# A change to a kernel

A Trainium2 kernel in raw Bass. Each change is traced through the code before it is run; then its result is given, and at the end why.

## The inputs

From the reference program:

~~~python
kernel_name = 'mk_cond_seq_d2_seqx_r4_29a394'
~~~

The reference program's inputs, by name, type and shape:

~~~text
x: float32 [16, 256, 256]
cond_2048: float32 [16, 512]
mask_BxSx1_fk1: float32 [16, 256, 1]
mask_BxS_ik0: int32 [16, 256]
L0_cond_ln_w: float32 [256]
L0_cond_ln_b: float32 [256]
L0_cond_Wq: float32 [256, 256]
L0_cond_bq: float32 [256]
L0_cond_Wk: float32 [256, 256]
L0_cond_bk: float32 [256]
L0_cond_Wv: float32 [256, 256]
L0_cond_bv: float32 [256]
L0_cond_W_emb: float32 [512, 512]
L0_cond_b_emb: float32 [512]
L0_cond_ln2_w: float32 [256]
L0_cond_ln2_b: float32 [256]
L0_cond_W_out: float32 [256, 256]
L0_cond_b_out: float32 [256]
L1_cond_norm_scale: float32 [256]
L1_cond_norm_bias: float32 [256]
L1_cond_Wq: float32 [256, 256]
L1_cond_bq: float32 [256]
L1_cond_Wk: float32 [256, 256]
L1_cond_bk: float32 [256]
L1_cond_Wv: float32 [256, 256]
L1_cond_bv: float32 [256]
L1_cond_film_emb_W: float32 [512, 512]
L1_cond_film_emb_b: float32 [512]
L1_cond_film_norm_scale: float32 [256]
L1_cond_film_norm_bias: float32 [256]
L1_cond_film_out_W: float32 [256, 256]
L1_cond_film_out_b: float32 [256]
~~~

## The kernel

This version passes the check below. Parts that the changes do not touch are left out, as marked.

~~~python
from contextlib import ExitStack
import concourse.bass as bass
from concourse import mybir
P = 128
ACT = mybir.ActivationFunctionType
ALU = mybir.AluOpType
F32 = mybir.dt.float32
F16 = mybir.dt.float16
I32 = mybir.dt.int32
AX_X = mybir.AxisListType.X
EPS = 1e-5
Z_SCALE = 256.0
W_SCALE = 64.0
G_SCALE = 64.0
QKV_SCALE = Z_SCALE * W_SCALE
G = 32
OUT_SCALE = G_SCALE * W_SCALE * 2.0
# ... lines 18 to 21 left out
class Item:
    def __init__(self, index, sequences, layers):
        self.index = index
        self.parity = index % 2
# ... lines 26 to 28 left out
        self.first_two = index < 2
        self.starts_layer = index % sequences == 0
def two_layers(nc, x, cond_t, mask0_row, mask1_row, mask0_col, mask1_col, identity, indicators,
               columns, rows, w_in, w_emb, w_out, out):
    B, S, D = x.shape
    L = w_in.shape[0]
    TE = w_emb.shape[1]
    T, C, EC = S // P, D // P, TE // P
    DH = (32, 16)
    HEADS = [D // d for d in DH]
    HC = [P // d for d in DH]
# ... lines 40 to 48 stand in the diff
    x_dram = x.rearrange("b (t p) f -> p b t f", p=P)
    out_dram = out.rearrange("b (t p) f -> p b t f", p=P)
    mask_dram = nc.dram_tensor("mask_rows", (L, B, S), F32, kind="Internal").ap()
    film_dram = nc.dram_tensor("film_rows", (L, 4 * B, P), F32, kind="Internal").ap()
    ctx = ExitStack()
    with ctx:
        def sb(name, shape, dt=F32):
            return ctx.enter_context(nc.sbuf_tensor(name, shape, dt))
        def pair(name, shape, dt=F32):
            return [sb(f"{name}{i}", shape, dt) for i in range(2)]
        def bank(name, banks=1):
            return ctx.enter_context(nc.psum_tensor(name, [P, banks * BANK], F32))
        def sem(name):
            return ctx.enter_context(nc.semaphore(name))
        x_all = sb("x_all", [P, B * N])
        ident = sb("ident", [P, P])
        head_ind = sb("head_ind", [P, sum(HC)])
        block_mask = [None, sb("block_mask1", [P, P])]
        col = sb("col", [P, L * COLUMNS])
        w_raw = [sb(f"w_raw{l}", [P, C * W]) for l in range(L)]
        wo_raw = [sb(f"wo_raw{l}", [P, C * D]) for l in range(L)]
        bo = 2 * D
        wemb = [sb(f"wemb{l}", [P, EC * 2 * D]) for l in range(L)]
        row_b = [sb(f"row_b{l}", [P, 3 * D]) for l in range(L)]
        w_hi = [sb(f"w_hi{l}", [P, C * W], F16) for l in range(L)]
        w_lo = [sb(f"w_lo{l}", [P, C * W], F16) for l in range(L)]
        lnw = [sb(f"lnw{l}", [P, C]) for l in range(L)]
        wo_hi = [sb(f"wo_hi{l}", [P, C * D], F16) for l in range(L)]
# ... lines 77 to 83 stand in the diff
        cond_tanh_half = sb("cond_tanh_half", [P, EC * B])
        film = [sb(f"film{l}", [P, 4 * B]) for l in range(L)]
        film_col = [sb(f"film_col{l}", [P, 4 * B]) for l in range(L)]
        film_row = [sb(f"film_row{l}", [4 * B, P]) for l in range(L)]
        v_mask = [sb(f"v_mask{l}", [P, B * T]) for l in range(L)]
        m0c = sb("m0c", [P, B * T])
        m1c = sb("m1c", [P, B * T], I32)
        m0r = sb("m0r", [B, S])
        m1r = sb("m1r", [B, S], I32)
        m_add = [sb(f"m_add{l}", [B, S]) for l in range(L)]
        neg_half = sb("neg_half", [P, T])
        z_plus = sb("z_plus", [P, 1])
# ... lines 96 to 102 stand in the diff
        k_neg, k_neg_max, k_sum = pair("k_neg", [P, C * S]), pair("k_neg_max", [P, C]), pair("k_sum", [P, C])
        ek, ek_row = pair("ek", [P, C * S]), pair("ek_row", [P, N])
        q_max, q_sub, eq = pair("q_max", [P, T * 16]), pair("q_sub", [P, N]), pair("eq", [P, N])
        eq_t, v = pair("eq_t", [P, C * S]), pair("v", [P, N])
        k_rsum, k_mask = pair("k_rsum", [P, C]), pair("k_mask", [P, C * HC[0]])
        att_e = [pair(f"att_e{l}_", [P, HEADS[l] * (DH[l] + 1)]) for l in range(L)]
        y_rsum, y_n = pair("y_rsum", [P, T * 16]), pair("y_n", [P, N])
        y_stats, y_mv, y_rstd = pair("y_stats", [P, T * 6]), pair("y_mv", [P, T * 3]), pair("y_rstd", [P, T])
        film_ab, y_z, h_half = pair("film_ab", [P, 2 * D]), pair("y_z", [P, N]), pair("h_half", [P, N])
        h = pair("h", [P, N])
        g_hi, g_lo = pair("g_hi", [P, N], F16), pair("g_lo", [P, N], F16)
        gt_hi, gt_lo = pair("gt_hi", [P, N], F16), pair("gt_lo", [P, N], F16)
        ps_k = bank("ps_k")
        ps_qv = bank("ps_qv", T)
        ps_eo = bank("ps_eo")
# ... lines 118 to 120 left out
        k_weight_row, qv_weight_row, film_sums = ps_y[:, 0:D], ps_y[:, BANK:2 * BANK], ps_y[:, 0:4 * B]
        film_part_rows = ps_y[:, BANK:BANK + 2 * D]
# ... lines 123 to 128 stand in the diff
        m_row_in = [sem(f"m_row_in{i}") for i in range(2)]
        mask_rows_made, mask_rows_out = sem("mask_rows_made"), sem("mask_rows_out")
        fold_ready, k_rows_done, qv_rows_done = map(sem, ("fold_ready", "k_rows_done", "qv_rows_done"))
        wk_full, wk_high, qv_row_made, wqv_full, wqv_high = map(
            sem, ("wk_full", "wk_high", "qv_row_made", "wqv_full", "wqv_high"))
        wk_ready = [sem(f"wk_ready{l}") for l in range(L)]
        wqv_ready = [sem(f"wqv_ready{l}") for l in range(L)]
        wo_hi_made, wo_ready = map(sem, ("wo_hi_made", "wo_ready"))
        film_parts_done, film_parts_in, part_sum_made = map(sem, ("film_parts_done", "film_parts_in", "part_sum_made"))
        film_done, film_made, film_mixed, film_col_ready = map(
            sem, ("film_done", "film_made", "film_mixed", "film_col_ready"))
        film_turned_done, film_row_ready = map(sem, ("film_turned_done", "film_row_ready"))
        film_out = [sem(f"film_out{l}") for l in range(L)]
# ... lines 142 to 149 stand in the diff
        gt_hi_in = [sem(f"gt_hi_in{i}") for i in range(2)]
        gt_lo_in = [sem(f"gt_lo_in{i}") for i in range(2)]
        k_done, k_neg_ready, ek_ready = map(sem, ("k_done", "k_neg_ready", "ek_ready"))
        qv_done = [sem(f"qv{t}_done") for t in range(T)]
        v_ready = [sem(f"v{t}_ready") for t in range(T)]
        q_max_ready, q_sub_ready, eq_ready = map(sem, ("q_max_ready", "q_sub_ready", "eq_ready"))
        eqt_done, ekr_done, ek_row_ready, eq_t_ready = map(sem, ("eqt_done", "ekr_done", "ek_row_ready", "eq_t_ready"))
        k_rsum_ready, k_mask_ready, ek_scaled, att_done, att_e_ready = map(
# ... lines 158 to 165 stand in the diff
        block = ctx.enter_context(nc.Block())
        def item(front, back):
            return Item(front - back, B, L)
        def at(j):
            return Item(j, B, L)
        def do(operation, a, *rest):
            if a.exists:
                operation(a, *rest)
        def part(tile, i, width=D):
            return tile[:, i * width:(i + 1) * width]
        def scaled(j):
# ... lines 177 to 182 stand in the diff
                                        film_ab[p][:, 0:D].unsqueeze(1).to_broadcast([P, T, D]), ALU.mult)
        def film_shift_of(a, engine):
            p = a.parity
            return engine.tensor_tensor(by_token(h[p][:, :]), by_token(h_half[p][:, :]),
                                        film_ab[p][:, D:2 * D].unsqueeze(1).to_broadcast([P, T, D]), ALU.add)
        def out_bank(a):
            return ps_k[:, :] if a.index in ASIDE else ps_eo[:, :]
# ... lines 190 to 194 left out
        def _(sp):
            def load(tile, source, sem):
                sp.dma_start(tile, source).then_inc(sem, 16)
            def load_columns(first, n, sem):
                load(w_raw[0][:, :].rearrange("p (c n) -> p c n", c=C)[:, :, first:first + n],
                     w_in[0].rearrange("(c p) n -> p c n", p=P)[:, :, first:first + n], sem)
            load(col[:, :], columns, col_in)
            load(m0r[:, :], mask0_row, mask_in)
# ... lines 203 to 209 stand in the diff
                    sp.dma_start(mask_dram[l], m_add[l][:, :]).then_inc(mask_rows_out, 16)
            def store_film_rows(l):
                sp.wait_ge(film_row_ready, l + 1)
                sp.dma_start(film_dram[l], film_row[l][:, :]).then_inc(film_out[l], 16)
            def film_rows_of(a):
# ... lines 215 to 217 left out
                if not a.first_two:
                    sp.wait_ge(*shifted(j - 2))
                rows_of_item = film_dram[a.layer, 4 * a.sequence:4 * a.sequence + 4].rearrange("k p -> (k p)")
                sp.dma_start(film_ab[p][:, :], rows_of_item.partition_broadcast(P)).then_inc(film_ab_in[p], 16)
            def mask_row(a):
                j, p = a.index, a.parity
                if j == 0:
                    sp.wait_ge(mask_rows_out, 16 * L)
                if not a.first_two:
                    sp.wait_ge(k_neg_ready, j - 1)
                sp.dma_start(m_row[p][:, :], mask_dram[a.layer, a.sequence].partition_broadcast(P)).then_inc(m_row_in[p], 16)
            def turned_z_free(a):
                if not a.first_two:
# ... lines 231 to 318 left out
        def _(act):
            def load(tile, source, sem):
                act.dma_start(tile, source).then_inc(sem, 16)
            def load_chunked(tile, source, chunks, sem):
                load(tile[:, :].rearrange("p (c n) -> p c n", c=chunks), source.rearrange("(c p) n -> p c n", p=P), sem)
# ... lines 324 to 335 left out
            act.wait_ge(consts_made, 1)
# ... lines 337 to 359 left out
            def k_weights_high(l):
                for c in range(C):
                    act.wait_ge(wk_full, C * l + c + 1)
                    w = slice(c * W, c * W + D)
                    nc.scalar.activation(w_hi[l][:, w], w_raw[l][:, w], ACT.Copy).then_inc(wk_high, 1)
            def qv_weights_high(l):
                for c in range(C):
                    act.wait_ge(wqv_full, C * l + c + 1)
                    w = slice(c * W + D, (c + 1) * W)
                    nc.scalar.activation(w_hi[l][:, w], w_raw[l][:, w], ACT.Copy).then_inc(wqv_high, 1)
            def out_weights_high(l):
                act.wait_ge(wo_in[l], 16)
                nc.scalar.activation(wo_hi[l][:, :], wo_raw[l][:, :], ACT.Copy, scale=W_SCALE).then_inc(wo_hi_made, 1)
# ... lines 373 to 380 left out
            def x_normalise(a):
                j, p = a.index, a.parity
                act.wait_ge(x_shift_ready, j + 1)
# ... lines 384 to 388 left out
                last.then_inc(z_ready, 1)
            def z_high(a):
                j, p = a.index, a.parity
                act.wait_ge(z_ready, j + 1)
# ... lines 393 to 413 left out
            def exp_k_turned(a):
# ... lines 415 to 418 left out
                nc.scalar.activation(ek_row[p][:, :], ps_eo[:, :], ACT.Copy).then_inc(ek_row_ready, 1)
# ... lines 420 to 570 left out
        def _(pool):
            pool.wait_ge(consts_made, 1)
            def indicators_in_place():
                pool.wait_ge(const_in, 32)
                first = 0
                for l in range(L):
# ... lines 577 to 582 left out
            def k_weights_low(l):
                for c in range(C):
                    pool.wait_ge(wk_high, C * l + c + 1)
                    w = slice(c * W, c * W + D)
                    last = pool.tensor_tensor(w_lo[l][:, w], w_raw[l][:, w], w_hi[l][:, w], ALU.subtract)
                last.then_inc(wk_ready[l], 1)
            def qv_weights_low(l):
                for c in range(C):
                    pool.wait_ge(wqv_high, C * l + c + 1)
                    w = slice(c * W + D, (c + 1) * W)
# ... lines 593 to 606 stand in the diff
            def y_power(a):
                j, p = a.index, a.parity
                pool.wait_ge(y_ve_ready, j + 1)
                if not a.first_two:
                    pool.wait_ge(y_z_ready, j - 1)
                pool.tensor_tensor(y_rstd[p][:, :], y_ve[p][:, :], neg_half[:, :], ALU.pow).then_inc(y_rstd_ready, 1)
            def k_scaled_heads(a):
                if a.layer == 0:
# ... lines 615 to 618 left out
                    if not a.first_two:
                        pool.wait_ge(att_e_ready, j - 1)
                    for c in range(C):
                        last = pool.tensor_scalar(part(k_mask[p], c, HC[0]), head_ind[:, 0:HC[0]], k_rsum[p][:, c:c + 1], 1.0,
                                                  ALU.mult, ALU.mult)
# ... lines 624 to 635 stand in the diff
                    j, p = a.index, a.parity
                    pool.wait_ge(y_z_ready, j + 1)
                    pool.wait_ge(film_ab_in[p], 8 * (j - p) + 16)
                    if not a.first_two:
                        pool.wait_ge(*shifted(j - 2))
                    film_scale_of(a, pool).then_inc(h_half_ready, 1)
            def film_shift(a):
                if a.index < SHIFT_ON_DVE:
                    j, p = a.index, a.parity
                    pool.wait_ge(h_half_ready, j + 1)
                    if not a.first_two:
                        pool.wait_ge(g_ready, j - 1)
                    film_shift_of(a, pool).then_inc(h_ready, 1)
            def add_out_bias(a):
                j, p = a.index, a.parity
                if a.starts_layer:
                    pool.wait_ge(rows_in[a.layer], 16)
                pool.wait_ge(z_ready, j + 1)
                pool.tensor_tensor(by_token(sequence_of(a)), by_token(sequence_of(a)),
# ... lines 655 to 668 stand in the diff
                add_out_bias(at(2))
                x_variance(at(4))
                x_power(at(4))
                k_scaled_heads(at(0))
                x_variance(at(5))
# ... lines 674 to 682 left out
                x_variance(at(6))
            def step(s):
# ... lines 685 to 695 left out
                do(x_variance, item(s, 0))
# ... lines 697 to 722 left out
        @block.vector
        def _(dve):
# ... lines 725 to 730 stand in the diff
                vec.memset(neg_half[:, :], -0.5).then_inc(consts_made, 1)
            def mask_rows():
                dve.wait_ge(mask_in, 32)
                vec.tensor_scalar(m_add[0][:, :], m0r[:, :], -1.0, MASK0 * QKV_SCALE, ALU.add, ALU.mult)\
                   .then_inc(mask_rows_made, 1)
                vec.tensor_scalar(m_add[1][:, :], m1r[:, :], 1.0, -MASK1, ALU.is_equal, ALU.mult)\
# ... lines 737 to 742 left out
            def value_masks():
                dve.wait_ge(cond_in, 48)
                vec.tensor_scalar(v_mask[0][:, :], m0c[:, :], 1.0 / QKV_SCALE, None, ALU.mult)
                last = vec.tensor_scalar(v_mask[1][:, :], m1c[:, :], 1.0, 1.0 / QKV_SCALE, ALU.not_equal, ALU.mult)
                last.then_inc(vmask_made, 1)
            def fold_columns(l):
                dve.wait_ge(col_in, 16)
                base = COLUMNS * l
                vec.tensor_scalar(lnw[l][:, :], col[:, base:base + C], W_SCALE, None, ALU.mult)
                for c in range(C):
                    w, b, bk = (col[:, base + i * C + c:base + i * C + c + 1] for i in range(3))
                    vec.tensor_scalar(part(kb[l], c, P), bk.to_broadcast([P, P]), W_SCALE / D, None, ALU.mult)
                    last = vec.tensor_scalar(part(fold[l], c, P), b.to_broadcast([P, P]), w, W_SCALE / D,
                                             ALU.subtract, ALU.mult)
                last.then_inc(fold_ready, 1)
            def full_weights(l, first, n, row, full):
                for c in range(C):
                    w = w_raw[l][:, c * W + first:c * W + first + n]
                    vec.scalar_tensor_tensor(w, w, lnw[l][:, c:c + 1], row, ALU.mult, ALU.add).then_inc(full, 1)
            def k_weights(l):
                dve.wait_ge(k_rows_done, l + 1)
                dve.wait_ge(fold_ready, l + 1)
                full_weights(l, 0, D, k_weight_row, wk_full)
            def k_weights_low(l):
# ... lines 767 to 787 stand in the diff
                vec.scalar_tensor_tensor(wo_lo[l][:, :], wo_raw[l][:, :], W_SCALE, wo_hi[l][:, :],
                                         ALU.mult, ALU.subtract).then_inc(wo_ready, 1)
            def silu_cond():
                dve.wait_ge(cond_tanh, 1)
                cond_of = cond_s[:, :].rearrange("p (c b) -> p c b", c=EC)[:, :, 0:B]
                vec.scalar_tensor_tensor(cond_of, cond_tanh_half[:, :].rearrange("p (c b) -> p c b", c=EC), 1.0,
                                         cond[:, :].rearrange("p (c b) -> p c b", c=EC), ALU.add, ALU.mult).then_inc(cond_silu, 1)
            def sum_of_parts():
                dve.wait_ge(const_in, 32)
                vec.tensor_reduce(part_sum[:, :], ident[:, :].rearrange("p (c b) -> p b c", c=EC)[:, 0:B, :], AX_X, ALU.add)\
                   .then_inc(part_sum_made, 1)
            def film_columns(l):
# ... lines 800 to 803 left out
                vec.scalar_tensor_tensor(by_chunk(film[l][:, :]), by_chunk(film_sums), 0.5, column(6, 2 * C),
                                         ALU.mult, ALU.add).then_inc(film_made, 1)
# ... lines 806 to 808 left out
                vec.scalar_tensor_tensor(it[:, 0:C, :], scale, 1.0, column(10, C), ALU.add, ALU.mult)
                vec.scalar_tensor_tensor(it[:, C:2 * C, :], scale, 1.0, column(12, C), ALU.add, ALU.mult).then_inc(film_mixed, 1)
                dve.wait_ge(film_mixed, l + 1)
                vec.tensor_tensor(it[:, C:2 * C, :], it[:, C:2 * C, :], shift, ALU.add).then_inc(film_col_ready, 1)
            def x_statistics(a):
                j, p = a.index, a.parity
                if j in dict(X_GROUPS):
                    dve.wait_ge(x_in[[first for first, _ in X_GROUPS].index(j)], 16)
                if a.layer == 1:
                    dve.wait_ge(x_new, j - B + 1)
                if not a.first_two:
                    dve.wait_ge(x_stats_ready, j - 1)
                for t in range(T):
                    last = vec.bn_stats(x_stats[p][:, 6 * t:6 * t + 6], part(sequence_of(a), t))
                last.then_inc(x_bn, 1)
            def x_aggregate(a):
                j, p = a.index, a.parity
                dve.wait_ge(x_bn, j + 1)
                if not a.first_two:
                    dve.wait_ge(x_shift_ready, j - 1)
# ... lines 829 to 834 stand in the diff
                if not a.first_two:
                    dve.wait_ge(z_ready, j - 1)
                vec.scalar_tensor_tensor(x_shift[p][:, :], x_mv[p][:, 0:2 * T:2], -1.0, x_rstd[p][:, :], ALU.mult, ALU.mult)                   .then_inc(x_shift_ready, 1)
            def z_low(a):
                j, p = a.index, a.parity
                dve.wait_ge(z_hi_ready, j + 1)
                if not a.first_two:
                    dve.wait_ge(zt_lo_in[p], 8 * (j - p))
                vec.scalar_tensor_tensor(z_lo[p][:, :], z[p][:, :], Z_SCALE, z_hi[p][:, :], ALU.add, ALU.subtract)\
                   .then_inc(z_lo_ready, 1)
            def k_shift(a):
# ... lines 846 to 848 left out
                if not a.first_two:
                    dve.wait_ge(ek_ready, j - 1)
                for c in range(C):
                    last = vec.tensor_tensor_reduce(out=part(k_neg[p], c), in0=part(ps_k, c), in1=m_row[p][:, :],
                                                    scale=-1.0 / QKV_SCALE, scalar=BIG, op0=ALU.add, op1=ALU.min,
                                                    accum_out=k_neg_max[p][:, c:c + 1])
                last.then_inc(k_neg_ready, 1)
            def k_sums(a):
# ... lines 857 to 860 left out
                if not a.first_two:
# ... lines 862 to 869 left out
            def q_maximum(a):
                q, q_m = q_views(a)
                if not a.first_two:
# ... lines 873 to 876 left out
                vec.tensor_reduce(q_m, q, AX_X, ALU.max).then_inc(q_max_ready, 1)
# ... lines 878 to 886 left out
            def att_scale(a):
# ... lines 888 to 897 left out
                if l == 0:
                    mask = k_mask[p][:, :].rearrange("p (c h) -> p c h", c=C)
                    vec.tensor_tensor(scaled[:, :, :, 0, :], strips.to_broadcast([P, C, HC[l], DH[l]]),
                                      mask.unsqueeze(3).to_broadcast([P, C, HC[l], DH[l]]), ALU.mult).then_inc(att_e_ready, 1)
                else:
                    mask = block_mask[l][:, :].rearrange("p (u h d) -> p u h d", u=P // G, d=DH[l])
                    for c in range(C):
                        last = vec.tensor_tensor(scaled[:, c], strips[:, c].unsqueeze(1).to_broadcast([P, P // G, G // DH[l], DH[l]]),
                                                 mask, ALU.mult)
# ... lines 907 to 913 left out
            def y_sums(a):
                _, sums, r = y_views(a)
                if not a.first_two:
# ... lines 917 to 919 left out
            def y_divide(a):
                j, p, l = a.index, a.parity, a.layer
                y, _, r = y_views(a)
                dve.wait_ge(y_rsum_ready, j + 1)
                if not a.first_two:
                    dve.wait_ge(y_bn, j - 1)
                    dve.wait_ge(y_z_ready, j - 1)
                vec.tensor_tensor(y_n[p][:, :].rearrange("p (t h d) -> p t h d", t=T, d=DH[l]), y,
                                  r.unsqueeze(3).to_broadcast([P, T, HEADS[l], DH[l]]), ALU.mult).then_inc(y_n_ready, 1)
            def y_statistics(a):
                j, p = a.index, a.parity
                dve.wait_ge(y_n_ready, j + 1)
                if not a.first_two:
                    dve.wait_ge(y_stats_ready, j - 1)
                for t in range(T):
                    last = vec.bn_stats(y_stats[p][:, 6 * t:6 * t + 6], part(y_n[p], t))
                last.then_inc(y_bn, 1)
# ... lines 937 to 944 stand in the diff
            def y_variance(a):
# ... lines 946 to 959 stand in the diff
                    dve.wait_ge(y_z_ready, j + 1)
                    dve.wait_ge(film_ab_in[p], 8 * (j - p) + 16)
                    dve.wait_ge(*shifted(j - 2))
                    film_scale_of(a, vec).then_inc(h_half_late, 1)
            def film_shift(a):
                if a.index >= SHIFT_ON_DVE:
# ... lines 966 to 968 left out
                    film_shift_of(a, vec).then_inc(h_late, 1)
            def gate(a):
                j, p = a.index, a.parity
                dve.wait_ge(th_ready, j + 1)
                vec.scalar_tensor_tensor(ps_g[:, :], ps_g[:, :], 1.0, h[p][:, :], ALU.add, ALU.mult).then_inc(g_ready, 1)
            def g_low(a):
                j, p = a.index, a.parity
                dve.wait_ge(g_hi_ready, j + 1)
                if not a.first_two:
                    dve.wait_ge(gt_lo_in[p], 8 * (j - p))
                vec.scalar_tensor_tensor(g_lo[p][:, :], ps_g[:, :], G_SCALE, g_hi[p][:, :], ALU.mult, ALU.subtract)\
                   .then_inc(g_lo_ready, 1)
            def residual(a):
# ... lines 982 to 984 left out
                vec.scalar_tensor_tensor(sequence_of(a), out_bank(a), 1.0 / OUT_SCALE, sequence_of(a),
                                         ALU.mult, ALU.add).then_inc(x_new, 1)
            constants()
            def first_steps():
                fold_columns(0)
# ... lines 990 to 1000 stand in the diff
                sum_of_parts()
# ... lines 1002 to 1014 stand in the diff
                x_statistics(at(4))
                x_statistics(at(5))
# ... lines 1017 to 1036 left out
                y_aggregate(at(0))
                att_scale(at(1))
                z_low(at(4))
# ... lines 1040 to 1046 stand in the diff
                y_divide(at(1))
                out_weights_low(0)
# ... lines 1049 to 1054 left out
            def step(s):
# ... lines 1056 to 1060 left out
                    out_weights_low(1)
                if s == 16:
# ... lines 1063 to 1069 stand in the diff
                do(residual, item(s, 10))
                do(q_shift, item(s, 4))
# ... lines 1072 to 1083 left out
            def last_steps():
                film_shift(at(28))
# ... lines 1086 to 1092 stand in the diff
                y_sums(at(30))
                att_scale(at(31))
# ... lines 1095 to 1099 left out
                y_aggregate(at(30))
                y_sums(at(31))
# ... lines 1102 to 1108 stand in the diff
                film_scale(at(30))
                gate(at(29))
# ... lines 1111 to 1117 stand in the diff
                g_low(at(30))
                film_shift(at(31))
# ... lines 1120 to 1127 left out
                step(s)
            last_steps()
# ... lines 1130 to 1136 stand in the diff
            TURNS_BEFORE_K_ROWS = (0, 1)
            K_ROWS_BEFORE_FILM = (1, 2)
# ... lines 1139 to 1142 left out
            Y_BEFORE_QV_ROWS = (0, 3)
            Y_BEFORE_FILM = (0, 11)
            Y_BEFORE_TURN = (0, 13)
            def k_weight_rows(l):
                pe.wait_ge(wk_in[0] if l == 0 else wqv_in[l], 16)
                pe.wait_ge(fold_ready, l + 1)
# ... lines 1149 to 1158 left out
                for c in range(C):
                    mm(k_weight_row, part(fold[l], c, P), w_raw[l][:, c * W:c * W + D], start=(c == 0), stop=False)
                for d in range(C):
                    last = mm(part(k_weight_row, d, P), part(kb[l], d, P), ident[:, :], start=False, stop=(d == C - 1))
                last.then_inc(k_rows_done, 1)
            def qv_weight_rows(l):
# ... lines 1165 to 1190 stand in the diff
                    last = mm(film_part_rows[c * G:(c + 1) * G], cond_s[:, c * G:(c + 1) * G],
                              wemb[l][:, c * 2 * D:(c + 1) * 2 * D], start=True, stop=True, tile_position=(0, c * G))
                last.then_inc(film_parts_done, 1)
            def film_part_sums(l):
# ... lines 1195 to 1204 left out
                for e in range(2 * C):
                    last = mm(film_sums[:, e * B:(e + 1) * B], film_parts[:, e * P:(e + 1) * P], part_sum[:, :],
                              start=True, stop=True)
                last.then_inc(film_done, 1)
            def turn_film(l):
# ... lines 1210 to 1218 left out
                turn(film_turned, film_col[l][:, :], ident[:, :]).then_inc(film_turned_done, 1)
# ... lines 1220 to 1303 left out
            def turn_exp_q(a, bank_before):
# ... lines 1305 to 1310 left out
                for c in range(C):
                    for t in range(T):
                        last = turn(ps_eq[:, c * S + t * P:c * S + (t + 1) * P],
                                    eq[p][:, t * D + c * P:t * D + (c + 1) * P], ident[:, :])
                last.then_inc(eqt_done, 1)
            def attend(a, bank_before):
# ... lines 1317 to 1325 left out
                for c in range(C):
                    for t in range(T):
                        for u in range(P // G):
                            tile = slice(t * D + c * P + u * G, t * D + c * P + (u + 1) * G)
                            last = mm(ps_eq[u * G:(u + 1) * G, c * G:(c + 1) * G], left[p][:, tile], right[p][:, tile],
                                      start=(t == 0), stop=(t == T - 1), tile_position=(0, u * G))
                last.then_inc(att_done, 1)
            def attention_out(a):
# ... lines 1334 to 1339 left out
                else:
                    pe.wait_ge(y_n_ready, j)
# ... lines 1342 to 1349 stand in the diff
                        pe.wait_ge(film_made, n + 1)
                    if j == Y_BEFORE_TURN[n]:
                        pe.wait_ge(film_row_ready, n + 1)
                for t in range(T):
                    for c in range(C):
                        last = mm(ps_y[:, t * BANK + c * E:t * BANK + (c + 1) * E], eq_t[p][:, c * S + t * P:c * S + (t + 1) * P],
                                  part(att_e[l][p], c, E), start=True, stop=True)
                last.then_inc(y_done, 1)
            def first_steps():
# ... lines 1359 to 1365 stand in the diff
                film_part_sums(0)
                turn_exp_k(at(0), at(-1))
# ... lines 1368 to 1450 left out
def kernel(**inputs):
# ... lines 1452 to 1455 left out
    P, B, S = 128, f["x"].shape[0], f["x"].shape[1]
    names = [dict(lw="L0_cond_ln_w", lb="L0_cond_ln_b", q="L0_cond_Wq", bq="L0_cond_bq", k="L0_cond_Wk", bk="L0_cond_bk",
                  v="L0_cond_Wv", bv="L0_cond_bv", e="L0_cond_W_emb", be="L0_cond_b_emb", l2w="L0_cond_ln2_w",
                  l2b="L0_cond_ln2_b", o="L0_cond_W_out", bo="L0_cond_b_out"),
             dict(lw="L1_cond_norm_scale", lb="L1_cond_norm_bias", q="L1_cond_Wq", bq="L1_cond_bq", k="L1_cond_Wk",
                  bk="L1_cond_bk", v="L1_cond_Wv", bv="L1_cond_bv", e="L1_cond_film_emb_W", be="L1_cond_film_emb_b",
                  l2w="L1_cond_film_norm_scale", l2b="L1_cond_film_norm_bias", o="L1_cond_film_out_W",
                  bo="L1_cond_film_out_b")]
# ... lines 1464 to 1491 left out
~~~

## The check

Each version is built for the chip and then run in the instruction-level simulator with its race detector on. The run must end, and the outputs must be finite and agree with the reference within bounds. A version can fail by a data race, a semaphore race, a deadlock, NaN or inf, wrong values, a read of memory that it has not written, or a refusal by the build. The simulator fills memory that was never written with NaN and refuses most reads of bytes that still belong to an earlier tile.

## Change 1, to the kernel above

~~~diff
--- before.py
+++ after.py
@@ -40,9 +40,9 @@
     N = T * D
     W = 3 * D
     LAST = B * L
-    UNUSED = 0
     SCALE_ON_DVE, SHIFT_ON_DVE = LAST - 2, LAST - 4
     ASIDE = (LAST - 3, LAST - 1)
+    X_VAR_ON_DVE = 4
     X_GROUPS = ((0, 1), (1, 1)) + tuple((i, 2) for i in range(2, B, 2))
     BANK = 512
     assert T == 2 and C == 2 and L == 2
@@ -77,7 +77,8 @@
         wo_lo = [sb(f"wo_lo{l}", [P, C * D], F16) for l in range(L)]
         fold = [sb(f"fold{l}", [P, C * P]) for l in range(L)]
         kb = [sb(f"kb{l}", [P, C * P]) for l in range(L)]
-        qv_row = [sb(f"qv_row{l}", [P, 2 * D]) for l in range(L)]
+        qv_row = sb("qv_row", [P, 2 * D])
+        bias_row, bias_ones = sb("bias_row", [1, 2 * D]), sb("bias_ones", [1, P])
         cond = sb("cond", [P, EC * B])
         cond_s = sb("cond_s", [P, EC * G])
         film_parts, part_sum = sb("film_parts", [P, 2 * D]), sb("part_sum", [P, B])
@@ -96,7 +97,7 @@
         act_first = sb("act_first", [P, T])
         x_stats, x_mv, x_rstd = pair("x_stats", [P, T * 6]), pair("x_mv", [P, T * 2]), pair("x_rstd", [P, T])
         x_ve, y_ve = pair("x_ve", [P, T]), pair("y_ve", [P, T])
-        x_shift, y_shift = pair("x_shift", [P, T]), pair("y_shift", [P, T])
+        x_shift, y_neg = pair("x_shift", [P, T]), pair("y_neg", [P, T])
         z, z_hi, z_lo = pair("z", [P, N]), pair("z_hi", [P, N], F16), pair("z_lo", [P, N], F16)
         zt_hi, zt_lo = pair("zt_hi", [P, N], F16), pair("zt_lo", [P, N], F16)
         m_row = pair("m_row", [P, S])
@@ -123,6 +124,7 @@
         film_turned = ps_y[0:4 * B, 0:P]
         const_in, cond_in, col_in, mask_in = map(sem, ("const_in", "cond_in", "col_in", "mask_in"))
         wk_in, wqv_in = [sem("wk_in0")], [sem(f"wqv_in{l}") for l in range(L)]
+        bias_in = sem("bias_in")
         rows_in = [sem(f"rows_in{l}") for l in range(L)]
         wo_in, wemb_in = [[sem(f"{n}_in{l}") for l in range(L)] for n in ("wo", "wemb")]
         x_in = [sem(f"x_in{i}") for i in range(len(X_GROUPS))]
@@ -142,8 +144,8 @@
         film_ab_in = [sem(f"film_ab_in{i}") for i in range(2)]
         cond_tanh, cond_silu, vmask_made = map(sem, ("cond_tanh", "cond_silu", "vmask_made"))
         consts_made, ind_made, block_mask_made = map(sem, ("consts_made", "ind_made", "block_mask_made"))
-        x_bn, x_stats_ready, x_ve_ready, x_rstd_ready, x_shift_ready, z_ready = map(
-            sem, ("x_bn", "x_stats_ready", "x_ve_ready", "x_rstd_ready", "x_shift_ready", "z_ready"))
+        x_bn, x_stats_ready, x_ve_early, x_ve_ready, x_rstd_ready, x_shift_ready, z_ready = map(
+            sem, ("x_bn", "x_stats_ready", "x_ve_early", "x_ve_ready", "x_rstd_ready", "x_shift_ready", "z_ready"))
         z_hi_ready, z_lo_ready = map(sem, ("z_hi_ready", "z_lo_ready"))
         zt_hi_in = [sem(f"zt_hi_in{i}") for i in range(2)]
         zt_lo_in = [sem(f"zt_lo_in{i}") for i in range(2)]
@@ -158,8 +160,8 @@
             sem, ("k_rsum_ready", "k_mask_ready", "ek_scaled", "att_done", "att_e_ready"))
         y_done, y_rsum_ready, y_n_ready, y_bn, y_stats_ready = map(
             sem, ("y_done", "y_rsum_ready", "y_n_ready", "y_bn", "y_stats_ready"))
-        y_ve_ready, y_rstd_ready, y_shift_ready, y_z_ready, h_half_ready, h_half_late, h_late = map(
-            sem, ("y_ve_ready", "y_rstd_ready", "y_shift_ready", "y_z_ready", "h_half_ready", "h_half_late", "h_late"))
+        y_ve_ready, y_rstd_ready, y_z_ready, h_half_ready, h_half_late, h_late = map(
+            sem, ("y_ve_ready", "y_rstd_ready", "y_z_ready", "h_half_ready", "h_half_late", "h_late"))
         h_ready, th_ready, g_ready, g_hi_ready, g_lo_ready = map(
             sem, ("h_ready", "th_ready", "g_ready", "g_hi_ready", "g_lo_ready"))
         x_plus_ready, o_done, x_new, out_out = map(sem, ("x_plus_ready", "o_done", "x_new", "out_out"))
@@ -177,6 +179,12 @@
             return (h_half_ready, j + 1) if j < SCALE_ON_DVE else (h_half_late, j - SCALE_ON_DVE + 1)
         def shifted(j):
             return (h_ready, j + 1) if j < SHIFT_ON_DVE else (h_late, j - SHIFT_ON_DVE + 1)
+        def varied(j):
+            return (x_ve_early, j + 1) if j < X_VAR_ON_DVE else (x_ve_ready, j - X_VAR_ON_DVE + 1)
+        def x_variance_of(a, engine):
+            p = a.parity
+            return engine.tensor_scalar(x_ve[p][:, :], x_mv[p][:, 1:2 * T:2], Z_SCALE ** -2, EPS * Z_SCALE ** -2,
+                                        ALU.mult, ALU.add)
         def film_scale_of(a, engine):
             p = a.parity
             return engine.tensor_tensor(by_token(h_half[p][:, :]), by_token(y_z[p][:, :]),
@@ -203,7 +211,8 @@
             load(m1r[:, :], mask1_row, mask_in)
             load_columns(0, D, wk_in[0])
             load_columns(D, 2 * D, wqv_in[0])
-            load(row_b[0][:, :], rows[0].partition_broadcast(P), rows_in[0])
+            load(bias_row[:, :], rows[0:1, 0:2 * D], bias_in)
+            load(row_b[0][:, bo:bo + D], rows[0, bo:bo + D].partition_broadcast(P), rows_in[0])
             def store_mask_rows():
                 sp.wait_ge(mask_rows_made, L)
                 for l in range(L):
@@ -593,14 +602,14 @@
                     last = pool.tensor_tensor(w_lo[l][:, w], w_raw[l][:, w], w_hi[l][:, w], ALU.subtract)
                 last.then_inc(wqv_ready[l], 1)
             def x_variance(a):
-                j, p = a.index, a.parity
-                pool.wait_ge(x_stats_ready, j + 1)
-                if not a.first_two:
+                if a.index >= X_VAR_ON_DVE:
+                    j = a.index
+                    pool.wait_ge(x_stats_ready, j + 1)
                     pool.wait_ge(x_rstd_ready, j - 1)
-                pool.tensor_scalar(x_ve[p][:, :], x_mv[p][:, 1:2 * T:2], Z_SCALE ** -2, EPS * Z_SCALE ** -2, ALU.mult, ALU.add)                    .then_inc(x_ve_ready, 1)
+                    x_variance_of(a, pool).then_inc(x_ve_ready, 1)
             def x_power(a):
                 j, p = a.index, a.parity
-                pool.wait_ge(x_ve_ready, j + 1)
+                pool.wait_ge(*varied(j))
                 if not a.first_two:
                     pool.wait_ge(z_ready, j - 1)
                 pool.tensor_tensor(x_rstd[p][:, :], x_ve[p][:, :], neg_half[:, :], ALU.pow).then_inc(x_rstd_ready, 1)
@@ -624,12 +633,12 @@
                     last.then_inc(k_mask_ready, 1)
             def normalise_y(a):
                 j, p = a.index, a.parity
-                pool.wait_ge(y_shift_ready, j + 1)
+                pool.wait_ge(y_rstd_ready, j + 1)
                 if not a.first_two:
                     pool.wait_ge(*scaled(j - 2))
                 for t in range(T):
-                    last = pool.tensor_scalar(part(y_z[p], t), part(y_n[p], t), y_rstd[p][:, t:t + 1],
-                                              y_shift[p][:, t:t + 1], ALU.mult, ALU.add)
+                    last = pool.tensor_scalar(part(y_z[p], t), part(y_n[p], t), y_neg[p][:, t:t + 1],
+                                              y_rstd[p][:, t:t + 1], ALU.add, ALU.mult)
                 last.then_inc(y_z_ready, 1)
             def film_scale(a):
                 if a.index < SCALE_ON_DVE:
@@ -655,14 +664,10 @@
                                    row_b[a.layer][:, bo:bo + D].unsqueeze(1).to_broadcast([P, T, D]), ALU.add)\
                     .then_inc(x_plus_ready, 1)
             def first_steps():
-                x_variance(at(0))
                 indicators_in_place()
                 x_power(at(0))
-                x_variance(at(1))
                 x_power(at(1))
-                x_variance(at(2))
                 x_power(at(2))
-                x_variance(at(3))
                 add_out_bias(at(0))
                 add_out_bias(at(1))
                 x_power(at(3))
@@ -725,6 +730,7 @@
             vec = nc.vector
             def constants():
                 vec.memset(z_plus[:, :], Z_SCALE)
+                vec.memset(bias_ones[:, :], W_SCALE / D)
                 for p in range(2):
                     vec.memset(y_mv[p][:, 2:3 * T:3], EPS)
                 vec.memset(cond_s[:, :].rearrange("p (c b) -> p c b", c=EC)[:, :, B:G], 0.0)
@@ -767,21 +773,26 @@
                 for c in range(C):
                     dve.wait_ge(wk_high, C * l + c + 1)
                     w = slice(c * W, c * W + D)
-                    last = vec.tensor_tensor(w_lo[l][:, w], w_raw[l][:, w], w_hi[l][:, w], ALU.subtract)
+                    last = vec.scalar_tensor_tensor(w_lo[l][:, w], w_raw[l][:, w], 1.0, w_hi[l][:, w], ALU.mult, ALU.subtract)
                 last.then_inc(wk_ready[l], 1)
             def qv_bias_row(l):
                 dve.wait_ge(qv_rows_done, l + 1)
                 dve.wait_ge(rows_in[l], 16)
-                vec.scalar_tensor_tensor(qv_row[l][:, :], row_b[l][:, 0:2 * D], W_SCALE / D, qv_weight_row, ALU.mult, ALU.add)\
+                vec.scalar_tensor_tensor(qv_row[:, :], row_b[l][:, 0:2 * D], W_SCALE / D, qv_weight_row, ALU.mult, ALU.add)\
                    .then_inc(qv_row_made, 1)
             def qv_weights(l):
-                dve.wait_ge(qv_row_made, l + 1)
-                full_weights(l, D, 2 * D, qv_row[l][:, :], wqv_full)
+                if l == 0:
+                    dve.wait_ge(qv_rows_done, 1)
+                    dve.wait_ge(fold_ready, 1)
+                    full_weights(l, D, 2 * D, qv_weight_row, wqv_full)
+                else:
+                    dve.wait_ge(qv_row_made, 1)
+                    full_weights(l, D, 2 * D, qv_row[:, :], wqv_full)
             def qv_weights_low(l):
                 for c in range(C):
                     dve.wait_ge(wqv_high, C * l + c + 1)
                     w = slice(c * W + D, (c + 1) * W)
-                    last = vec.tensor_tensor(w_lo[l][:, w], w_raw[l][:, w], w_hi[l][:, w], ALU.subtract)
+                    last = vec.scalar_tensor_tensor(w_lo[l][:, w], w_raw[l][:, w], 1.0, w_hi[l][:, w], ALU.mult, ALU.subtract)
                 last.then_inc(wqv_ready[l], 1)
             def out_weights_low(l):
                 dve.wait_ge(wo_hi_made, l + 1)
@@ -829,6 +840,13 @@
                 for t in range(T):
                     last = vec.bn_aggr(x_mv[p][:, 2 * t:2 * t + 2], x_stats[p][:, 6 * t:6 * t + 6])
                 last.then_inc(x_stats_ready, 1)
+            def x_variance(a):
+                if a.index < X_VAR_ON_DVE:
+                    j = a.index
+                    dve.wait_ge(x_stats_ready, j + 1)
+                    if not a.first_two:
+                        dve.wait_ge(x_rstd_ready, j - 1)
+                    x_variance_of(a, vec).then_inc(x_ve_early, 1)
             def x_offset(a):
                 j, p = a.index, a.parity
                 dve.wait_ge(x_rstd_ready, j + 1)
@@ -937,8 +955,6 @@
             def y_aggregate(a):
                 j, p = a.index, a.parity
                 dve.wait_ge(y_bn, j + 1)
-                if not a.first_two:
-                    dve.wait_ge(y_z_ready, j - 1)
                 for t in range(T):
                     last = vec.bn_aggr(y_mv[p][:, 3 * t:3 * t + 2], y_stats[p][:, 6 * t:6 * t + 6])
                 last.then_inc(y_stats_ready, 1)
@@ -946,14 +962,10 @@
                 j, p = a.index, a.parity
                 dve.wait_ge(y_stats_ready, j + 1)
                 if not a.first_two:
-                    dve.wait_ge(y_rstd_ready, j - 1)
-                vec.tensor_reduce(y_ve[p][:, :], y_mv[p][:, :].rearrange("p (t k) -> p t k", k=3)[:, :, 1:3], AX_X, ALU.add)                   .then_inc(y_ve_ready, 1)
-            def y_offset(a):
-                j, p = a.index, a.parity
-                dve.wait_ge(y_rstd_ready, j + 1)
-                if not a.first_two:
                     dve.wait_ge(y_z_ready, j - 1)
-                vec.scalar_tensor_tensor(y_shift[p][:, :], y_mv[p][:, 0:3 * T:3], -1.0, y_rstd[p][:, :], ALU.mult, ALU.mult)                   .then_inc(y_shift_ready, 1)
+                vec.tensor_scalar(y_neg[p][:, :], y_mv[p][:, 0:3 * T:3], -1.0, None, ALU.mult)
+                vec.tensor_reduce(y_ve[p][:, :], y_mv[p][:, :].rearrange("p (t k) -> p t k", k=3)[:, :, 1:3], AX_X, ALU.add)\
+                   .then_inc(y_ve_ready, 1)
             def film_scale(a):
                 if a.index >= SCALE_ON_DVE:
                     j, p = a.index, a.parity
@@ -990,11 +1002,13 @@
                 fold_columns(1)
                 x_statistics(at(0))
                 x_aggregate(at(0))
+                x_variance(at(0))
                 mask_rows()
                 block_masks()
                 x_offset(at(0))
                 x_statistics(at(1))
                 x_aggregate(at(1))
+                x_variance(at(1))
                 x_offset(at(1))
                 z_low(at(0))
                 silu_cond()
@@ -1002,13 +1016,14 @@
                 k_weights(0)
                 x_statistics(at(2))
                 k_weights_low(0)
-                qv_bias_row(0)
                 x_aggregate(at(2))
+                x_variance(at(2))
                 x_statistics(at(3))
                 qv_weights(0)
                 z_low(at(1))
                 x_offset(at(2))
                 x_aggregate(at(3))
+                x_variance(at(3))
                 k_shift(at(0))
                 qv_weights_low(0)
                 value_masks()
@@ -1040,7 +1055,6 @@
                 y_variance(at(0))
                 q_maximum(at(2))
                 k_sums(at(2))
-                y_offset(at(0))
                 q_shift(at(2))
                 k_shift(at(3))
                 y_sums(at(1))
@@ -1063,7 +1077,6 @@
                     film_columns(1)
                 do(gate, item(s, 8))
                 do(q_maximum, item(s, 4))
-                do(y_offset, item(s, 6))
                 do(x_offset, item(s, 1))
                 if s == 8:
                     qv_bias_row(1)
@@ -1086,7 +1099,6 @@
                 y_variance(at(29))
                 gate(at(27))
                 att_scale(at(30))
-                y_offset(at(29))
                 q_maximum(at(31))
                 g_low(at(27))
                 q_shift(at(31))
@@ -1102,7 +1114,6 @@
                 y_variance(at(30))
                 g_low(at(28))
                 y_divide(at(31))
-                y_offset(at(30))
                 y_statistics(at(31))
                 residual(at(26))
                 y_aggregate(at(31))
@@ -1111,7 +1122,6 @@
                 y_variance(at(31))
                 film_shift(at(30))
                 g_low(at(29))
-                y_offset(at(31))
                 residual(at(27))
                 gate(at(30))
                 film_scale(at(31))
@@ -1130,7 +1140,6 @@
         @block.tensor
         def _(pe):
             mm, turn = nc.tensor.matmul, nc.tensor.transpose
-            QV_ROWS_BEFORE_PARTS = (1, 2)
             PARTS_BEFORE_QV_ROWS = (0, 1)
             Y_BEFORE_PARTS = (0, 9)
             FILMS_BEFORE_K_ROWS = (0, 1)
@@ -1165,26 +1174,28 @@
                 pe.wait_ge(wqv_in[l], 16)
                 pe.wait_ge(fold_ready, l + 1)
                 if l:
-                    pe.wait_ge(qv_row_made, l)
+                    pe.wait_ge(wqv_full, C)
                 if PARTS_BEFORE_QV_ROWS[l]:
                     pe.wait_ge(film_parts_in, PARTS_BEFORE_QV_ROWS[l])
                 if Y_BEFORE_QV_ROWS[l]:
                     pe.wait_ge(y_n_ready, Y_BEFORE_QV_ROWS[l])
                 for c in range(C):
                     last = mm(qv_weight_row, part(fold[l], c, P), w_raw[l][:, c * W + D:(c + 1) * W],
-                              start=(c == 0), stop=(c == C - 1))
+                              start=(c == 0), stop=(l == 1 and c == C - 1))
+                if l == 0:
+                    pe.wait_ge(consts_made, 1)
+                    pe.wait_ge(bias_in, 16)
+                    last = mm(qv_weight_row, bias_ones[:, :], bias_row[:, :], start=False, stop=True)
                 last.then_inc(qv_rows_done, 1)
-            def unused_products():
-                pe.wait_ge(rows_in[0], 16)
-                for _ in range(UNUSED):
-                    mm(ps_eo[:, :], ident[:, :], row_b[0][:, 0:2 * D], start=True, stop=True)
             def film_products(l):
                 pe.wait_ge(wemb_in[l], 16)
                 pe.wait_ge(cond_silu, 1)
                 if l:
                     pe.wait_ge(film_parts_in, l)
-                if QV_ROWS_BEFORE_PARTS[l]:
-                    pe.wait_ge(qv_row_made, QV_ROWS_BEFORE_PARTS[l])
+                if l == 0:
+                    pe.wait_ge(wqv_full, C)
+                else:
+                    pe.wait_ge(qv_row_made, 1)
                 if Y_BEFORE_PARTS[l]:
                     pe.wait_ge(y_n_ready, Y_BEFORE_PARTS[l])
                 for c in range(EC):
@@ -1342,8 +1353,8 @@
                 for n in range(L):
                     if j == Y_BEFORE_K_ROWS[n]:
                         pe.wait_ge(wk_full, C * (n + 1))
-                    if j == Y_BEFORE_QV_ROWS[n]:
-                        pe.wait_ge(qv_row_made, n + 1)
+                    if n and j == Y_BEFORE_QV_ROWS[n]:
+                        pe.wait_ge(qv_row_made, n)
                     if j == Y_BEFORE_PARTS[n]:
                         pe.wait_ge(film_parts_in, n + 1)
                     if j == Y_BEFORE_FILM[n]:
@@ -1359,7 +1370,6 @@
                 k_weight_rows(0)
                 qv_weight_rows(0)
                 project_k(at(0))
-                unused_products()
                 film_products(0)
                 project_qv(at(0), 0)
                 project_qv(at(0), 1)
~~~

### Trace

1. The diff in order.
- Constants: `UNUSED` goes, `X_VAR_ON_DVE = 4` comes.
- SBUF: one `qv_row`, new `bias_row` [1, 512] and `bias_ones` [1, 128]; `y_shift` becomes `y_neg`.
- Semaphores: `bias_in` and `x_ve_early` added, `y_shift_ready` removed.
- Helpers `varied` and `x_variance_of`.
- SP: bias row load, and `row_b[0]` loaded only in columns 512:768.
- Pool: `x_variance` only for items from 4, `x_power` waits on `varied`, `normalise_y` takes add then mult; four early calls removed.
- DVE: memset of `bias_ones`, low weights by `scalar_tensor_tensor`, `qv_weights(0)` reads PSUM, new `x_variance`, changed `y_aggregate` and `y_variance`, no `y_offset`.
- PE: bias product in `qv_weight_rows(0)`, waits moved to `wqv_full`, `unused_products` removed.

2. Does `row_b[0]` still have a reader of columns 0:512? Its readers were `qv_bias_row(0)` and `unused_products`, both gone. `add_out_bias` reads `bo:bo + D`, 512:768, after `rows_in[0]` reaches 16. Those bytes are loaded. No unwritten read remains in the printed code.

3. The bias product is `mm(qv_weight_row, bias_ones[:, :], bias_row[:, :], start=False, stop=True)`. Contraction is 1, M is 128 and N is 512 fp32: one bank, bank 1 of `ps_y`. Each output gains (W_SCALE / D) * bias[n], exactly what the old `qv_bias_row` added. For layer 0 the group is start at c=0, no stop at c=1, stop on the bias product; for layer 1 the stop is at c=1. The bits set by the first product make the third add, as the Trainium skill's PSUM page describes. Output columns and partitions match the two earlier products.

4. Who writes the operands? `bias_row` comes from one DMA with `bias_in` to 16, and PE waits for 16. `bias_ones` is a DVE memset before the `neg_half` memset that carries `consts_made`; PE waits for 1. The VectorE queue is strict FIFO by the PSUM page, and the increment sits on the later engine instruction. Both reads are covered. Both operands are fp32 in SBUF starting at partition 0, legal for PE.

5. Bank 1 of `ps_y` is now read longer, by both passes of `full_weights(0, 256, 512, qv_weight_row, wqv_full)`. Can PE overwrite it in between? The next PE writer is `film_products(0)`, which waits `wqv_full` >= 2, C increments. `project_k(at(0))` writes `ps_k`. Item 0's attention output lost its `qv_row_made` wait, but `film_products(0)` precedes it on PE and already waited. `qv_weight_rows(1)` waits 2 as well. Bank conflict suspicion closed by `pe.wait_ge(wqv_full, C)`.

6. Does that later wait close a cycle? DVE reaches `qv_weights(0)` after `k_weights_low(0)`, `x_aggregate(2)`, `x_variance(2)` and `x_statistics(3)`. These need `wk_high` 2 from ACT, `x_shift_ready` 1, `x_rstd_ready` 1 and `x_stats_ready` 2. None needs `film_products(0)` or anything PE does after it. `k_shift(0)` comes after `qv_weights(0)` and needs `project_k(0)`, which precedes the blocked PE instruction. PE's `wk_ready` comes from `k_weights_low(0)`, also earlier. No cycle.

7. `qv_row_made` now counts to 1 only. Printed waits: `qv_weights(1)` for 1, `film_products(1)` for 1, item 3's attention output for n=1. None asks for 2. `qv_weight_rows(1)` waits `y_n_ready` 3, items 0 to 2, while item 3 waits for the row: consistent. The single `qv_row` is written only for layer 1. `qv_weights(0)` in place on `w_raw[0]` waits `qv_rows_done` 1, so PE has finished reading it; `lnw[0]` is covered by `fold_ready` 1.

8. Variance handoff. Items 0..3 give `x_ve_early` 1..4. Item 4 gives `x_ve_ready` 1 and `varied(4)` is 4-4+1 = 1; item 17 gives 14; item 31 gives 28. DVE's item 2 waits `x_rstd_ready` 1, so `x_power(0)` has read `x_ve[0]`; item 3 waits 2. Pool's item 4 waits 3, so `x_power(2)` has finished and had itself waited for DVE's write. `x_mv[0]` is rewritten by `x_aggregate(2)` after `x_shift_ready` 1, which follows `x_power(0)`, which follows the variance read. The same-engine variance reads of `x_mv` wait `x_stats_ready` j+1, needed because the skill's VectorE page says program order alone leaves such reads stale. All closed.

9. Does Pool's start block? Pool does `indicators_in_place`, then `x_power(0)`, `(1)`, `(2)`. `x_power(2)` needs `x_ve_early` 3 and `z_ready` 1; DVE issues the third variance without needing `x_rstd_ready` 3. `x_offset(2)` needs 3 and comes later. `x_power(3)` needs early 4 and `z_ready` 2; DVE's fourth variance needs only `x_rstd_ready` 2. `x_offset(0)` still needs only `x_power(0)`. No circular wait in the printed lines.

10. The y path computes (y_n + (-mean)) * rstd, equal to the former y_n*rstd - mean*rstd. `y_neg` is written just before the reduce that increments `y_ve_ready`; Pool waits for that in `y_power`, then waits `y_rstd_ready` j+1 before `normalise_y`. Both scalars and `y_n` are visible. `y_neg[p]` is rewritten only after `y_z_ready` j-1, item j-2's last reader. `y_ve[p]` is freed by the same count, since `y_z` follows `y_rstd`. That wait formerly stood in `y_aggregate(j)`, just ahead, so it adds no cycle.

11. `y_aggregate(j)` lost its wait before overwriting `y_mv[p]`. Could `y_variance(j-2)` still read it? `y_bn` j+1 needs `y_n_ready` j+1, and `y_divide(j)` waited `y_z_ready` j-1, which needs `y_rstd` and `y_ve` of item j-2. The negation comes before that reduce. For j=31 this is `y_z_ready` 30, item 29. For j=2 it is 1, item 0. Pool no longer reads `y_mv`. Closed by `dve.wait_ge(y_z_ready, j - 1)` in `y_divide`.

12. The low halves as w*1.0 - w_hi give the old values, in SBUF on DVE with legal operands. SBUF change is -4096 + 2048 + 2048 + 512 = 512 bytes per partition. Semaphores grow by one. Uses in left-out lines of the removed names cannot be checked.

13. Weighing: no printed line gives a failure. The riskiest new access is DVE's two-pass read of the PSUM row while PE proceeds, closed by the `wqv_full` wait; the next is the `y_mv` overwrite, closed through `y_divide`. A pass is forecast, with small doubt over the one-row product and unseen lines.

Verdict before the run: it passes the check (chance of passing: 88 in 100).

### Result

The version passed the check.

## Why change 1 passed

A near version read memory that it had not written, or went out of bounds:

~~~text
RuntimeError: Attempt to read data for sbuf tensor row_b0 (id: 17) accessed memory that's uninitialized
~~~

From that version to this one:

~~~diff
--- before.py
+++ after.py
@@ -1017,5 +1017,4 @@
                 x_statistics(at(2))
                 k_weights_low(0)
-                qv_bias_row(0)
                 x_aggregate(at(2))
                 x_variance(at(2))
~~~

The easiest place to break was the narrowed load. `load(row_b[0][:, bo:bo + D], ...)` now fills columns 512 to 767 only, so nothing writes columns 0 to 511 of `row_b[0]`.

The near version differs by one call, `qv_bias_row(0)`. Its instruction reads `row_b[l][:, 0:2 * D]`, all of it in the unloaded part, and `dve.wait_ge(rows_in[l], 16)` orders only the narrower load. The message names `row_b0` and uninitialized memory, which fits those lines. The rule is the check's refusal of a read of unwritten memory.

This version drops the call. The bias goes instead into `bias_row` by its own load and is added by `mm(qv_weight_row, bias_ones[:, :], bias_row[:, :], start=False, stop=True)`, behind `pe.wait_ge(bias_in, 16)` and `pe.wait_ge(consts_made, 1)`. `qv_weights(0)` reads `qv_weight_row` from PSUM. The remaining printed reader, `add_out_bias`, takes only `bo:bo + D`.

The longer PSUM read is kept apart from the next PE writer of that bank by `pe.wait_ge(wqv_full, C)` in `film_products(0)`. With the call kept, `qv_row_made` would also reach 1 early, the count that the layer 1 waits ask for; what that would do was not run.

On a chip. No chip run of this version is shown, and a pass in the simulator leaves that open.

The trace in hindsight. The forecast was right. Step 2 decided it, by asking who still reads columns 0:512; steps 3 to 5 covered the replacement. One detail of step 2 is false: "Its readers were `qv_bias_row(0)` and `unused_products`". `UNUSED` was 0, so `range(UNUSED)` issued no product and only `qv_bias_row(0)` read them. Step 6 lists "`x_stats_ready` 2", the wait of `x_statistics(3)`, but omits the 3 that `x_variance(2)` needs; DVE's own `x_aggregate(2)` supplies it, so its finding stands. Step 9 says that "DVE's fourth variance needs only `x_rstd_ready` 2", which is false: it also waits for `x_stats_ready` 4, and `x_offset(2)`, which waits for `x_rstd_ready` 3, stands ahead of it on DVE. `x_power(2)` needs neither, so no cycle follows. Step 11's "Pool no longer reads `y_mv`" is also wrong, since no printed Pool line read it before the change; the reader that went was DVE's `y_offset`. Step 12's sum is right: 512 bytes. Steps 9 and 12 leave left-out lines open. The pass settles, for the simulator, the doubt about the one-row product and those unseen lines.

To carry over. When a change narrows the load of a buffer because its data now comes by another path, list every call that still reads the dropped columns, including calls made for the other layer through a shared function, and check that each is gone. A wait on the load's semaphore does not show that the columns read were loaded.
